# A change to a kernel

A Trainium2 kernel in raw Bass. Each change is traced through the code before it is run; then its result is given, and at the end why.

## The inputs

From the reference program:

~~~python
kernel_name = 'mk_macaron_d2_jaxref_r8_69f16f'
~~~

The reference program's inputs, by name, type and shape:

~~~text
L0_attn_x: float32 [16, 256, 128]
L0_attn_w_qkv: float32 [384, 128]
L0_attn_w_proj: float32 [128, 128]
L0_ffn_W_r: float32 [128, 128]
L0_ffn_W_k: float32 [128, 128]
L0_ffn_W_v: float32 [128, 128]
L0_ffn_mu_r: float32 [128]
L0_ffn_mu_k: float32 [128]
L1_attn_Wq: float32 [128, 128]
L1_attn_bq: float32 [128]
L1_attn_Wk: float32 [128, 128]
L1_attn_Wv: float32 [128, 128]
L1_attn_bv: float32 [128]
L1_attn_Wo: float32 [128, 128]
L1_attn_bo: float32 [128]
L1_attn_lna_w: float32 [128]
L1_attn_lnb_w: float32 [128]
L1_attn_lnc_w: float32 [8]
L1_attn_lnd_w: float32 [8]
L1_attn_lq_w: float32 [8, 8]
L1_attn_lq_b: float32 [8]
L1_attn_lk_w: float32 [8, 8]
L1_attn_lk_b: float32 [8]
L1_attn_lv_w: float32 [8, 8]
L1_attn_lv_b: float32 [8]
L1_attn_threshold: float32 []
L1_attn_temp_base: float32 []
L1_attn_factor: float32 []
L1_ffn_Wr: float32 [128, 8]
L1_ffn_br: float32 [8]
L1_ffn_W1: float32 [8, 128, 256]
L1_ffn_b1: float32 [8, 256]
L1_ffn_W2: float32 [8, 256, 128]
L1_ffn_b2: float32 [8, 128]
~~~

## The kernel

This version passes the check below. Parts that the changes do not touch are left out, as marked.

~~~python
from contextlib import ExitStack
import numpy as np
import concourse.bass as bass
from concourse import mybir
F32 = mybir.dt.float32
BF16 = mybir.dt.bfloat16
I32 = mybir.dt.int32
ALU = mybir.AluOpType
ACT = mybir.ActivationFunctionType
AX = mybir.AxisListType
P = 128
B, T, C = 16, 256, 128
H, HD = 16, 8
NT = T // P
# ... lines 15 to 17 left out
GT = GB * NT
NG = B // GB
# ... lines 20 to 25 stand in the diff
FIRST = NG - 2
ND = FIRST + AHEAD + 1
# ... lines 28 to 31 left out
QT = 4
QUADS = (SLOTS + QT - 1) // QT
MIN_SIZE, MAX_ITER = 64, 3
UP_WIN, DOWN_WIN, UP_DIFF, DOWN_DIFF = 1.1, 0.9, 0.05, 0.001
# ... lines 36 to 42 stand in the diff
SC = HD ** -0.25
INV_SQRT = HD ** -0.5
ROWS_QK = 9 * HD
ROW_WIN = ROWS_QK
ROW_MAX = ROWS_QK + 1
ROWS_P1 = ROWS_QK + 1
ROWS_P2 = ROW_MAX + 6
HP = H // 2
NGV = H // HG
PLANE = C * T
ROWS_T = 8 * HD
PARTS = (3, 3, 2)
W_Q0, W_K0, W_V0, W_P0, W_R, W_K, W_V, W_Q1, W_O1, W_K1, W_V1 = range(11)
def macaron_kernel(nc, a, out):
    ctx = ExitStack()
    with ctx:
        def sb(name, shape, dt=F32):
            return ctx.enter_context(nc.sbuf_tensor(name, shape, dt))
# ... lines 61 to 63 left out
        def head(hp, u):
            s, j = hp // 4, hp % 4
            return H // 2 + 2 * ((j + 2) % 4) + s if u else 2 * j + s
# ... lines 67 to 80 left out
        def sem(name):
            if name not in made:
                made[name] = ctx.enter_context(nc.semaphore(name))
            return made[name]
# ... lines 85 to 111 left out
        ident = sb("ident", [P, P])
        ident_b = sb("ident_b", [P, P], BF16)
# ... lines 114 to 119 stand in the diff
        pos_row = sb("pos_row", [P, T])
        pos_col = sb("pos_col", [P, NT])
# ... lines 122 to 131 left out
        mix = sb("mix", [P, 8, T])
        dy, xr, xk, er, rec, kr, ka, gated = [mix[:, i, :] for i in range(8)]
# ... lines 134 to 150 stand in the diff
        rstd_k = sb("rstd_k", [P, GT])
        qk32 = sb("qk32", [P, 2, T])
# ... lines 153 to 159 stand in the diff
        hln = sb("hln", [P, GT * H])
        hrs = sb("hrs", [P, GT * H])
# ... lines 162 to 172 left out
        s_sum = sb("s_sum", [P, NT, H])
        s_u = sb("s_u", [P, NT, H])
# ... lines 175 to 239 left out
        ahead_b = k_const[:, 0:P]
# ... lines 241 to 246 left out
        ps_q = pb("ps_q", [P, 2, 512])
        ps_k = pb("ps_k", [P, 2, 512])
        ps_o = pb("ps_o", [P, 2, 512])
# ... lines 250 to 255 stand in the diff
        scr_k = nc.dram_tensor("scr_k", (B, 3 * PLANE), BF16, kind="Internal").ap()
# ... lines 257 to 263 left out
        def on_all(src, dims):
            return bass.AP(src.tensor, 0, [[0, P]] + dims)
        def col(j):
            return cols[:, j:j + 1]
# ... lines 268 to 275 stand in the diff
            if isinstance(j, int):
# ... lines 277 to 300 left out
        def within(n, low, high):
            return not isinstance(n, int) or low <= n <= high
# ... lines 303 to 312 left out
        def mix2(b):
            return place(mix_order, 2, b, (2, 6))
# ... lines 315 to 385 left out
        def _(sp):
# ... lines 387 to 418 left out
            sp.wait_ge(sem("consts"), MASK_CONSTS)
# ... lines 420 to 428 left out
            def hold():
                sp.sem_inc(sem("held"), 1)
# ... lines 431 to 483 left out
            def fast_operands(f, b, p, half):
                sp.wait_ge(sem("fast_scores"), (f + B - 1) * HP)
# ... lines 486 to 529 left out
            sp.sem_inc(sem("fast_parts_out"), 32)
            sp.sem_inc(sem("K_out"), 48 * GB)
            sp.sem_inc(sem("parts_out"), 16)
            sp.sem_inc(sem("k_parts_out"), 48)
            def causal_operands(f, p, half):
# ... lines 535 to 540 left out
                if not isinstance(f, int) or f >= 2:
                    sp.wait_ge(sem("fast_scores"), (f - 1) * HP)
# ... lines 543 to 564 left out
            sp.wait_ge(sem("consts"), CONSTS + 7)
# ... lines 566 to 628 left out
        def _(pool):
            done = [0]
            def const(ins):
                ins.then_inc(sem("consts"), 1)
                done[0] += 1
                pool.wait_ge(sem("consts"), done[0])
            def select(t, op, fill, base, pattern, step):
                const(pool.affine_select(out=t, in_=t, compare_op=op, fill=fill, base=base, pattern=pattern,
                                         channel_multiplier=step))
            const(pool.memset(ident[:, :], 0.0))
            select(ident[:, :], ALU.not_equal, 1.0, 0, [[-1, P]], 1)
# ... lines 640 to 646 stand in the diff
            for t in (block_mask, tri):
                const(pool.memset(t[:, :, :], 1.0))
            for p in range(2):
                const(pool.memset(v_st[p][:, :, :, :], 0.0))
                const(pool.memset(v_heads(p)[:, :, :, HD:HD + 1], 1.0))
            select(ident_b[:, :], ALU.not_equal, 1.0, 0, [[-1, P]], 1)
            select(mask_q[:, :], ALU.is_ge, MASKED, 0, [[0, 2], [-1, P]], 1)
            select(mask_k[:, :], ALU.is_ge, MASKED, 0, [[0, 2], [1, P]], -1)
            for j in range(3):
                select(k_const[:, :], ALU.not_equal, 1.0, -(ROW_MAX + 2 * j), [[0, T]], 1)
                select(sel_l[:, :], ALU.not_equal, 1.0, -(ROW_MAX + 2 * j + 1), [[0, P]], 1)
            def masks():
                select(block_mask[:, :, :], ALU.is_ge, 0.0, 0, [[-HD, H], [0, HD]], 1)
                select(block_mask[:, :, :], ALU.is_ge, 0.0, HD - 1, [[HD, H], [0, HD]], -1)
                select(behind[:, :], ALU.is_gt, 0.0, 0, [[-1, P]], 1)
                select(tri[:, :, :], ALU.is_gt, 0.0, 0, [[1, EXP], [-1, EXP]], 0)
                const(pool.iota(pos_row[:, :], pattern=[[1, T]], base=0, channel_multiplier=0,
                                allow_small_or_imprecise_dtypes=True))
# ... lines 665 to 673 stand in the diff
            def mix_step(i, l):
# ... lines 675 to 682 left out
            def mix_add(i, b):
                pool.wait_ge(sem("F_gated"), i + 1)
# ... lines 685 to 723 left out
            def causal_keep(n, hp):
                g, j = hp * 2 // HG, hp * 2 % HG
                pool.wait_ge(sem("fast_exp"), n * HP + hp + 1 + 2)
# ... lines 727 to 731 left out
            def causal_round(n, p, half):
# ... lines 733 to 747 left out
                if second:
                    mix_step(mix2(n - 2), norm3(n - 2))
# ... lines 750 to 753 left out
                if second:
                    mix_square(mix2(n - 2))
                    mix_gate(mix2(n - 2))
# ... lines 757 to 760 left out
                if second:
                    mix_add(mix2(n - 2), n - 2)
            pool.sem_inc(sem("F_x"), 1)
            mix_step(mix1(0), norm1(0))
            masks()
            mix_square(mix1(0))
# ... lines 767 to 773 stand in the diff
            mix_step(mix1(2), norm1(2))
# ... lines 775 to 783 left out
            ffn(mix2(B - 2), norm3(B - 2), B - 2)
            ffn(mix2(B - 1), norm3(B - 1), B - 1)
# ... lines 786 to 882 left out
            def fast_focus():
                pool.sem_inc(sem("query_t"), 1)
                pool.sem_inc(sem("fast_q_new"), B)
# ... lines 886 to 930 left out
        def _(act):
# ... lines 932 to 935 left out
            def rsqrt(pre, n, per, var, tmp, res, scale=1.0):
                act.wait_ge(named(pre, "_mom"), (n * per + per) * (2 if per > 1 else 1))
                act.activation(tmp, var, ACT.Ln, scale=scale, bias=EPS).then_inc(named(pre, "_rstd"), 1)
                act.wait_ge(named(pre, "_rstd"), before(pre, "_rstd") + n * 2 + 1)
                act.activation(res, tmp, ACT.Exp, scale=-0.5).then_inc(named(pre, "_rstd"), 1)
            def token_norm(l, mv, lnv, rstd):
                rsqrt("T", l, NT, mv[:, 0:NT, 1], lnv[:, 0:NT], rstd[:, 0:NT])
            def ffn_tokens(i, l, bank):
# ... lines 944 to 946 left out
                copy(y_t[:, 1:T + 1], MIX_BANK[bank][:, 0:T]).then_inc(sem("T_ytc"), 1)
            def ffn_hidden(i, bank):
                act.wait_ge(sem("F_rk"), i + 1)
                if not isinstance(i, int) or i:
                    act.wait_ge(sem("F_gated"), i)
# ... lines 952 to 956 left out
                act.activation(er[:, :], er[:, :], ACT.Exp, scale=-1.0).then_inc(sem("F_ln"), 1)
                act.wait_ge(sem("F_ln"), i * 3 + 2)
                act.activation(er[:, :], er[:, :], ACT.Ln, bias=1.0).then_inc(sem("F_ln"), 1)
            def ffn_sigmoid(i):
                act.wait_ge(sem("F_sum"), i + 1)
                act.activation(rec[:, :], er[:, :], ACT.Exp, scale=-1.0).then_inc(sem("F_rec"), 1)
# ... lines 963 to 967 left out
            def split(n, s):
                act.wait_ge(sem("qk32"), (n + B) * 2 + 2)
                copy(parts[:, 0:s, 0, :], qk32[:, 0:s, :]).then_inc(sem("part_hi"), 1)
                act.wait_ge(sem("part_rest"), n + B + 1)
                copy(parts[:, 0:s, 1, :], rest[:, 0:s, :]).then_inc(sem("part_mid"), 1)
            def causal_front(n, l):
# ... lines 974 to 977 left out
                copy(qk32[:, 0, :], ps_m[:, 1, 0:T], INV_SQRT).then_inc(sem("qk32"), 1)
                copy(qk32[:, 1, :], ps_m[:, 1, T:2 * T]).then_inc(sem("qk32"), 1)
                split(n, 2)
            def focus_front(n, f):
# ... lines 982 to 986 left out
                copy(qk32[:, 0, :], ps_m[:, 0, 0:T]).then_inc(sem("qk32"), 2)
                split(n, 1)
            def maxima(n, causal):
                if causal:
                    act.wait_ge(sem("ml_m"), n + 1)
                    act.activation(ml[:, :, 1, :], ml[:, :, 0, :], ACT.Exp, bias=-CLIP).then_inc(sem("ml_l"), 1)
# ... lines 993 to 998 left out
            def exps(n, causal):
                w = 3 * P if causal else 2 * T
                for h in range(H):
# ... lines 1002 to 1005 left out
                    act.activation(e_buf[g % 2][:, h % HG, 0:w], ps_k[:, h % 2, 0:w], ACT.Exp)\
# ... lines 1007 to 1011 left out
            def evacuate(n, g):
                act.wait_ge(sem("values_done"), n * (H // HG) + g + 1 + 2)
                copy(o_sb[:, g, :], ps_o[:, g % 2, (g // 2) * T:(g // 2 + 1) * T]).then_inc(sem("o_evac"), 1)
# ... lines 1015 to 1017 left out
            def causal_parts(f):
                act.wait_ge(sem("G_qk"), f + 1)
                copy(qk32[:, 0, :], ps_m[:, 0, 0:T], INV_SQRT).then_inc(sem("qk32"), 1)
                copy(qk32[:, 1, :], ps_m[:, 0, T:2 * T]).then_inc(sem("qk32"), 1)
                act.wait_ge(sem("qk32"), f * 2 + 2)
# ... lines 1023 to 1030 stand in the diff
                    act.wait_ge(sem("fast_v"), f)
                copy(v_tok[:, :, :, :].rearrange("p t h d -> p (t h d)"), ps_m[:, 0, 0:T]).then_inc(sem("G_vc"), 1)
            def causal_exps(n, hp):
# ... lines 1034 to 1036 left out
                act.wait_ge(sem("fast_scores"), n * HP + hp + 1)
                act.activation(e_buf[g % 2][:, hp * 2 % HG:hp * 2 % HG + 2, 0:3 * P], ps_k[:, :, 0:3 * P],
                               ACT.Exp, bias=SHIFT).then_inc(sem("fast_exp"), 1)
            def evacuate_heads(n):
                act.wait_ge(sem("fast_values"), n * NGV + NGV + 2)
                act.wait_ge(sem("fast_o_t"), n + 1)
# ... lines 1043 to 1049 stand in the diff
            def causal_out(b):
                act.wait_ge(sem("A_ott"), b + 1)
                copy(o_t[:, :], ps_m[:, 1, 0:T]).then_inc(sem("A_otc"), 1)
            def causal_round(n, p, half):
                before, first, second, ahead = within(n, 1, B), within(n, 0, B - 4), within(n, 2, B), within(n, 0, B - 3)
# ... lines 1055 to 1064 stand in the diff
                    ffn_hidden(mix1(n + 3), 0)
                causal_exps(n, 3)
                if second:
                    ffn_tokens(mix2(n - 2), norm3(n - 2), 1)
# ... lines 1069 to 1073 left out
                if isinstance(n, int) and n == B - 2:
# ... lines 1075 to 1080 left out
                if second:
                    ffn_hidden(mix2(n - 2), 1)
# ... lines 1083 to 1105 left out
            def mix_logits(m, pre="M"):
                act.wait_ge(named(pre, "_lmax"), before(pre, "_lmax") + turn(m) + 1)
                to = lexp_s[part((m - ND) // 2)][:, m % 2 * GT:m % 2 * GT + GT, :] if chosen(m) else lexp[:, 0:GT, :]
                act.activation(to, eq_[:, :, 0, :], ACT.Exp).then_inc(named(pre, "_lexp"), 1)
# ... lines 1110 to 1114 left out
            def hidden(m, e):
                act.wait_ge(sem("M_out"), m * EXP + tiles_past(m, QUADS) + e + 1)
                for f in range(NF):
                    j = e * NF + f
                    act.wait_ge(sem("M_h"), m * EXP * NF + tiles_past(m, SLOTS) + j + 1)
                    bank = (ps_q, ps_k)[j % 4 // 2][:, j % 2, :]
# ... lines 1121 to 1189 left out
            def pair_exps(n, hp):
# ... lines 1191 to 1193 left out
                act.wait_ge(sem("fast_scores"), (n + B) * HP + hp + 1)
                act.activation(e_buf[g % 2][:, hp * 2 % HG:hp * 2 % HG + 2, :], (ps_q, ps_k)[hp % 2][:, :, :],
                               ACT.Exp).then_inc(sem("fast_exp"), 1)
# ... lines 1197 to 1265 left out
            act.sem_inc(sem("exp_done"), 2)
            act.sem_inc(sem("M_relu"), 4)
            act.sem_inc(sem("fast_exp"), 2)
            act.sem_inc(sem("fast_evac"), 1)
            act.sem_inc(sem("G_vc"), 1)
# ... lines 1271 to 1299 left out
            act.activation(temps[:, Q_SC, :], temps[:, T_LN, :], ACT.Exp, scale=-0.5).then_inc(sem("setup_scalar"), 1)
# ... lines 1301 to 1385 left out
        def _(pe):
# ... lines 1387 to 1394 left out
            def ffn_hidden(i, bank):
                pe.wait_ge(sem("F_mix"), i * 2 + 2)
                bank = MIX_BANK[bank]
# ... lines 1398 to 1400 left out
                mm(bank[:, 0:T], w_t[:, W_K, :], xk[:, :], start=True, stop=True).then_inc(sem("F_rk"), 1)
# ... lines 1402 to 1412 left out
            def causal_front(n, l):
# ... lines 1414 to 1417 left out
                for t in range(NT):
                    last = mm(ps_o[:, 0, t * P:(t + 1) * P], z_t[:, t * P:(t + 1) * P], w_t[:, W_V0, :],
# ... lines 1420 to 1425 left out
            def values_front(f):
                pe.wait_ge(sem("qk32"), f * 2 + 2)
                for t in range(NT):
# ... lines 1429 to 1455 stand in the diff
                for u in range(2):
                    h, o = head(hp, u), ps_k[:, u, :]
                    mm(o[:, 0:P], k[0:ROWS_P1, h, P:2 * P], q[0:ROWS_P1, h, P:2 * P], start=True, stop=True)
                    last = mm(o[:, P:3 * P], k[0:ROWS_P1, h, 0:P], q[0:ROWS_P1, h, :], start=True, stop=True)
                last.then_inc(sem("fast_scores"), 1)
            def causal_values(n, p, g):
                pe.wait_ge(sem("causal_kept"), n * HP + (g + 1) * HG // 2)
# ... lines 1463 to 1465 left out
                for kt in range(NT):
                    for j in range(HG):
                        h = in_group(g, j)
                        at, low = VW * column_tile(h), h // (H // 2) * T
                        if kt:
                            last = mm(ps_o[at:at + VW, 0, low + P:low + T], v_st[p][:, kt, h, :], e_buf[g % 2][:, j, 0:P],
                                      start=False, stop=True, tile_position=(0, at), skip_group_check=True)
                        else:
                            last = mm(ps_o[at:at + VW, 0, low:low + T], v_st[p][:, kt, h, :],
                                      e_buf[g % 2][:, j, P:3 * P], start=g == 0, stop=False, tile_position=(0, at),
                                      skip_group_check=True)
                last.then_inc(sem("fast_values"), 1)
            def sums_t():
                for t in range(NT):
# ... lines 1480 to 1492 stand in the diff
                    last = tr(ps_m[:, 1, t * P:(t + 1) * P], o_tok[:, t, :, :].rearrange("p h d -> p (h d)"))
# ... lines 1494 to 1500 left out
            def value_sums(n, p):
                if not isinstance(n, int) or n >= 1:
# ... lines 1503 to 1509 left out
            def causal_round(n, p, half):
                before, first, second, ahead = within(n, 1, B), within(n, 0, B - 4), within(n, 2, B), within(n, 0, B - 3)
                b = n - 1
                for hp in range(HP):
                    row_scores(n, p, half, hp)
                    causal_scores(n, p, hp)
# ... lines 1516 to 1523 stand in the diff
                    elif hp == 1:
                        if isinstance(n, int) and n == B - 1:
# ... lines 1526 to 1528 left out
                    elif hp == 2:
                        if first:
                            ffn_hidden(mix1(n + 3), 0)
# ... lines 1532 to 1540 stand in the diff
                            ffn_out(mix1(n + 3), 0)
                    elif hp == 4:
# ... lines 1543 to 1545 left out
                    elif hp == 5:
                        if before:
                            causal_project(b)
                        if ahead:
                            if first:
                                pe.wait_ge(sem("F_gated"), mix1(n + 3) + 1)
# ... lines 1552 to 1554 left out
                        if second:
                            ffn_hidden(mix2(n - 2), 1)
                    elif hp == 6:
# ... lines 1558 to 1583 left out
            def maxima_scores(n, p, causal):
                pe.wait_ge(sem("operands_in"), n * 64 + 64)
                q, k = q_st[p], k_st[p]
                for h in range(H):
                    pe.wait_ge(sem("max_done"), n * H + h + 1)
                    o = ps_q[:, h % 2, :]
                    if causal:
                        mm(o[:, P:3 * P], ident_b[:, :], mask_q[:, :], start=True, stop=False, skip_group_check=True)
                        mm(o[:, 0:2 * P], q[0:ROWS_P1, h, P:2 * P], k[0:ROWS_P1, h, :], start=False, stop=False,
                           skip_group_check=True)
# ... lines 1594 to 1608 left out
            def products(n, p, causal):
# ... lines 1610 to 1633 left out
                for h in range(H):
                    pe.wait_ge(sem("exp_done"), n * H + h + 1)
                    o = ps_k[:, h % 2, :]
                    if causal:
                        mm(o[:, 0:2 * P], ident_b[:, :], mask_k[:, :], start=True, stop=False, skip_group_check=True)
                        mm(o[:, 0:P], k[0:ROWS_P2, h, P:2 * P], q[0:ROWS_P2, h, P:2 * P], start=False, stop=False,
                           skip_group_check=True)
                        last = mm(o[:, P:3 * P], k[0:ROWS_P2, h, 0:P], q[0:ROWS_P2, h, :], start=False, stop=True,
                                  skip_group_check=True)
# ... lines 1643 to 1704 left out
            def hidden(m, u, e):
                for f in range(NF):
                    j = e * NF + f
                    pe.wait_ge(sem("M_relu"), m * EXP * NF + tiles_past(m, SLOTS) + j + 1)
                    bank = (ps_q, ps_k)[j % 4 // 2][:, j % 2, :]
# ... lines 1710 to 1727 left out
            def key_product(g, w, free, at):
                pe.wait_ge(sem(free), at)
# ... lines 1730 to 1836 left out
            def pair_scores(n, p, half, hp):
                pe.wait_ge(sem("fast_exp"), (n + B) * HP + hp + 1)
                if hp == 0:
                    pe.wait_ge(sem(f"fast_operands_in_{p}"), half * 128 + 128 - B // 2 * 64)
                bank = (ps_q, ps_k)[hp % 2]
                for t in range(NT):
                    for u in range(2):
                        at, h = slice(64 * u, 64 * u + ROWS_T), head(hp, u) % HP
                        last = mm(bank[:, u, t * T:(t + 1) * T], k_st[p][at, h, t * P:(t + 1) * P], q_st[p][at, h, :],
                                  start=True, stop=True, tile_position=(64 * u, 0))
                last.then_inc(sem("fast_scores"), 1)
            def fast_values(n, p, g):
                pe.wait_ge(sem("fast_exp"), (n + B) * HP + (g + 1) * HG // 2 + 2)
# ... lines 1850 to 1852 left out
                for kt in range(NT):
                    for j in range(HG):
                        h = in_group(g, j)
                        at, low = VW * column_tile(h), h // (H // 2) * T
                        last = mm(ps_o[at:at + VW, p, low:low + T], v_st[p][:, kt, h, :],
                                  e_buf[g % 2][:, j, kt * T:(kt + 1) * T], start=g == 0 and kt == 0, stop=kt == NT - 1,
                                  tile_position=(0, at), skip_group_check=True)
                last.then_inc(sem("fast_values"), 1)
            def back_tokens(n, b, it):
                pe.wait_ge(sem("fast_evac"), n + B + 1 + 1)
# ... lines 1863 to 1869 stand in the diff
                    last = tr(ps_m[:, 1, t * P:(t + 1) * P], o_tok[:, t, :, :].rearrange("p h d -> p (h d)"))
# ... lines 1871 to 1877 left out
            def change_sum(it, bank):
                pe.wait_ge(sem("d_total"), it + 1)
                mm(ps_m[:, bank, 0:1], ones[:, :], dtot[:, :], start=True, stop=True).then_inc(sem("d_sum"), 1)
            def fast_focus():
                last_group(lambda g, u: mixture(g, u, 0, True, True, more=lambda g, e: ahead(0, g, e)))
                for it in range(MAX_ITER):
                    final = it == MAX_ITER - 1
                    def body(n, b, p, half):
                        first = isinstance(b, int) and b == 0
# ... lines 1887 to 1992 left out
            pe.sem_inc(sem("operands_free"), 2)
            pe.sem_inc(sem("values_done"), 2)
            pe.sem_inc(sem("M_out"), 2)
            pe.sem_inc(sem("fast_values"), 2)
# ... lines 1997 to 2004 left out
            pe.wait_ge(sem("F_gated"), mix1(0) + 1)
            tokens_t("T", norm1(2), y, MIX_BANK[2], NT)
# ... lines 2007 to 2013 stand in the diff
            pe.wait_ge(sem("setup_vector"), 1)
# ... lines 2015 to 2018 left out
            tokens_t("T", norm2(1), y, ps_m[:, 0, :], NT)
# ... lines 2020 to 2026 stand in the diff
                .then_inc(sem("setup_tensor"), 1)
            mm(ps_q[:, 1, 0:P], bv_rep[:, :], block_w[:, 2, :], start=True, stop=True)\
                .then_inc(sem("setup_tensor"), 1)
            pe.wait_ge(sem("setup_scalar"), 5)
            pe.wait_ge(sem("F_gated"), mix1(2) + 1)
            causal_steps(pe, causal_round)
            causal_values(B - 1, 1, NGV - 1)
            pe.wait_ge(sem("F_gated"), mix2(B - 3) + 1)
            tokens_t("T", norm3(B - 2), y_b, MIX_BANK[1], NT)
            causal_back(B - 1)
            ffn_hidden(mix2(B - 2), 1)
            ffn_out(mix2(B - 2), 1)
# ... lines 2039 to 2041 left out
            mm(ps_m[:, 0, 0:1], ones[:, :], safe[:, 0:1], start=True, stop=True).then_inc(sem("setup_tensor"), 1)
            pe.wait_ge(sem("F_gated"), mix2(B - 2) + 1)
# ... lines 2044 to 2095 left out
            def tile_out(c, i, e):
                j, r, k, t = c * SLOTS + i, order_in(c) * SLOTS + i, c * QUADS + i // QT, i % QT
                if t == 0:
                    own = order_in(c) * QUADS + i // QT
                    pe.wait_ge(sem("M_comb"), past("M_comb", c, part(c) * QUADS + max(own - 1, 0)))
# ... lines 2101 to 2108 left out
            def ahead(k, g, e):
# ... lines 2110 to 2118 left out
                if (g, e) == (1, 1):
                    pe.wait_ge(sem("consts"), CONSTS + 8)
# ... lines 2121 to 2134 left out
            def tiles(k):
                first = CHUNKS[k][0]
                pe.wait_ge(sem("D_slots"), first * 2 + 1)
                at = []
# ... lines 2139 to 2168 left out
        def _(dve):
            tt, ts, stt, red = dve.tensor_tensor, dve.tensor_scalar, dve.scalar_tensor_tensor, dve.tensor_reduce
# ... lines 2171 to 2181 left out
            def hold():
                dve.sem_inc(sem("held"), 1)
# ... lines 2184 to 2202 left out
            def mix_inputs(i):
                dve.wait_ge(sem("F_dy"), i + 1)
                stt(xr[:, :], dy[:, :], col(MU_R), y_t[:, 0:T], ALU.mult, ALU.add).then_inc(sem("F_mix"), 1)
                stt(xk[:, :], dy[:, :], col(MU_K), y_t[:, 0:T], ALU.mult, ALU.add).then_inc(sem("F_mix"), 1)
            def mix_gated(i, bank):
# ... lines 2208 to 2210 left out
                stt(gated[:, :], MIX_BANK[bank][:, 0:T], 0.5, rec[:, :], ALU.mult, ALU.mult).then_inc(sem("F_gated"), 1)
# ... lines 2212 to 2217 left out
            def causal_front(n, l, p, b):
                hold()
                layernorm("T", l, of_x(b), of(y), NT)
                dve.wait_ge(sem("G_v"), n + B + 1)
# ... lines 2222 to 2247 stand in the diff
                dve.wait_ge(sem("v_sums_c"), b + 1)
                dve.wait_ge(sem("fast_o_t"), b + 1 + 1)
                hold()
                tt(s_sum[:, :, :], BACK_HEADS[:, :, :, HD], low_behind[:, :].unsqueeze(2).broadcast_to([P, NT, H]), ALU.add)
                stt(o_tok[:, :, :, :], vs[:, 0:NT, :, :], LOW, BACK_HEADS[:, :, :, 0:HD], ALU.mult, ALU.add)\
# ... lines 2253 to 2261 stand in the diff
                s(stt(s_den[:, :, :], s_u[:, :, :], P_EPS * T, s_sum[:, :, :], ALU.mult, ALU.add))
# ... lines 2263 to 2297 left out
            def causal_round(n, p, half):
                before, first, second, ahead = within(n, 1, B), within(n, 0, B - 4), within(n, 2, B), within(n, 0, B - 3)
                b = n - 1
# ... lines 2301 to 2308 stand in the diff
                    mix_stats(0, 0)
# ... lines 2310 to 2313 left out
                row_maxima(n, 2)
# ... lines 2315 to 2318 left out
                row_maxima(n, 3)
                if before:
                    causal_normalise(b)
                if isinstance(n, int) and n == B - 2:
                    mix_norm(0, 0, "M", y2)
                row_maxima(n, 4)
                if isinstance(n, int) and n == B - 1:
# ... lines 2326 to 2416 left out
            def mix_ranks(m, pre="M"):
# ... lines 2418 to 2439 left out
                own = part((m - ND) // 2)
# ... lines 2441 to 2499 left out
            def key_keys(g):
# ... lines 2501 to 2507 left out
                red(hvar[:, :], heads(sqr, GT), AX.X, ALU.add).then_inc(sem("K_mom"), 1)
# ... lines 2509 to 2613 left out
            def query_deviations(f, src):
# ... lines 2615 to 2620 left out
                red(hvar[:, 0:NT * H], heads(sqr, NT), AX.X, ALU.add).then_inc(sem("query_mom"), 1)
# ... lines 2622 to 2636 left out
            def focus_back(n, f, b, it):
# ... lines 2638 to 2652 left out
                if it == 0:
                    hold()
                    red(dsum[:, bass.ds(b, 1)], ot, AX.X, ALU.add, apply_absolute_value=True).then_inc(sem("d_part"), 1)
# ... lines 2656 to 2667 left out
                else:
                    ts(o_prev[:, :], heads_out[:, b, :], c1(DONE), None, ALU.mult).then_inc(sem("d_diff"), 1)
                    dve.wait_ge(sem("d_diff"), B * 2 + b + 1)
                    stt(ot, ot, c1(KEEP), o_prev[:, :], ALU.mult, ALU.add).then_inc(sem("O_o"), 1)
# ... lines 2672 to 2692 left out
            def evacuate_heads(n, p):
                dve.wait_ge(sem("fast_values"), (n + B) * NGV + NGV + 2)
                dve.wait_ge(sem("fast_o_t"), n + B + 1)
                hold()
                dve.tensor_copy(o_sb[:, 0:2, :], ps_o[:, p, :].rearrange("p (r t) -> p r t", r=2)).then_inc(sem("fast_evac"), 1)
            def normalise(n, it):
                dve.wait_ge(sem("fast_q_new"), n + B if it < MAX_ITER - 1 else (MAX_ITER - 1) * B + B)
                dve.wait_ge(sem("fast_o_t"), n + B + 1 + 1)
                hold()
                dve.reciprocal(s_rec[:, :, :], BACK_HEADS[:, :, :, HD]).then_inc(sem("focus_norm"), 1)
# ... lines 2703 to 2709 left out
            def change(n, b, it):
# ... lines 2711 to 2722 left out
                else:
                    ts(o_prev[:, :], heads_out[:, b, :], c1(DONE), None, ALU.mult).then_inc(sem("d_diff"), 1)
                    dve.wait_ge(sem("d_diff"), B + b + 1)
                    stt(ot, ot, c1(KEEP), o_prev[:, :], ALU.mult, ALU.add).then_inc(sem("O_o"), 1)
# ... lines 2727 to 2733 left out
            def fast_focus():
                dve.sem_inc(sem("fast_hi"), 1)
                dve.sem_inc(sem("O_x"), 1)
# ... lines 2737 to 2839 left out
            def link(ins):
                ins.then_inc(sem("control"), 1)
                step_at[0] += 1
                dve.wait_ge(sem("control"), step_at[0])
# ... lines 2844 to 2896 left out
            dve.sem_inc(sem("max_done"), 2)
            dve.sem_inc(sem("clamp_done"), 2)
            dve.sem_inc(sem("K_hi"), 1)
            dve.sem_inc(sem("M_comb"), 2)
            dve.sem_inc(sem("o_evac"), 2)
# ... lines 2902 to 2917 left out
            dve.wait_ge(sem("consts"), MASK_CONSTS)
# ... lines 2919 to 2924 left out
            dve.wait_ge(sem("F_rk"), mix1(1) + 1)
# ... lines 2926 to 2932 stand in the diff
            for j in range(3):
# ... lines 2934 to 2937 left out
            for row in (block_w[:, 0, :], block_w[:, 1, :], rows[:, R_LQ, :], rows[:, R_LK, :]):
                per = row.rearrange("p (h d) -> p h d", h=H)
                link(red(hvar[:, 0:H], per, AX.X, ALU.add))
                link(stt(per, hvar[:, 0:H].unsqueeze(2).broadcast_to([P, H, HD]), -1.0 / HD, per, ALU.mult, ALU.add))
# ... lines 2942 to 2954 stand in the diff
            back_normed(B - 2)
            mix_inputs(mix2(B - 2))
# ... lines 2957 to 2959 left out
            mix_gated(mix2(B - 2), 1)
            link(red(safe[:, 1:2], top[:, :], AX.X, ALU.max))
            link(ts(safe[:, 0:1], safe[:, 1:2], MAX_SAFE, None, ALU.is_le))
            link(tt(corr2[:, :, :].rearrange("p h d -> p (h d)"), w_t[:, W_V0, :], w_t[:, W_V0, :], ALU.mult))
# ... lines 2964 to 2973 stand in the diff
            dve.wait_ge(sem("setup_tensor"), 8)
            link(ts(c1(T0), ps_m[:, 0, 0:1], float(P) - 0.5, None, ALU.is_lt))
# ... lines 2976 to 2978 left out
            mix_inputs(mix2(B - 1))
            mix_gated(mix2(B - 1), 1)
# ... lines 2981 to 2997 left out
            def tile_experts(c):
                s = Steps("M_step", STEP_AT["tile", c], 9)
                w, own = CT * EXP, part(c)
# ... lines 3001 to 3026 left out
                ts(expert[c], owner[own], float(EXP - 1), None, ALU.min).then_inc(sem("D_slots"), 1)
                s.end()
            def slot_numbers(c):
                s = Steps("M_step", STEP_AT["slot", c], 6)
                at, lane, tile = slot_i[part(c)]
# ... lines 3032 to 3043 left out
            def slot_weights(c):
                s = Steps("M_step", STEP_AT["weight", c], 6)
                own, share = part(c), weigh[part(c)]
# ... lines 3047 to 3091 left out
            def ahead(k, g, e):
# ... lines 3093 to 3104 left out
                if (g, e) == (1, 1):
                    dve.wait_ge(sem("consts"), CONSTS + 8)
# ... lines 3107 to 3195 left out
~~~

## The check

Each version is built for the chip and then run in the instruction-level simulator with its race detector on. The run must end, and the outputs must be finite and agree with the reference within bounds. A version can fail by a data race, a semaphore race, a deadlock, NaN or inf, wrong values, a read of memory that it has not written, or a refusal by the build. The simulator fills memory that was never written with NaN and refuses most reads of bytes that still belong to an earlier tile.

## Change 1, to the kernel above

~~~diff
--- before.py
+++ after.py
@@ -20,6 +20,8 @@
 HG = 4
 VW = 32
 OW = VW // 2
+RH = P // 2
+SEGS = 5
 CB = 4
 CT = CB * NT
 AHEAD = 3
@@ -36,7 +38,7 @@
 EPS = 1e-5
 CLIP, DEN_EPS, P_EPS = 100.0, 1e-6, 1e-8
 MASKED = -1.0e30
-MAX_SAFE, CLIP_SAFE, V_SAFE = 55.0, 80.0, 60.0
+MAX_SAFE, V_SAFE = 55.0, 60.0
 SHIFT = 18.0
 LOW = float(np.exp(np.float64(SHIFT - CLIP)))
 SAFE = 60.0
@@ -114,6 +116,7 @@
         ones = sb("ones", [P, P])
         ones_b = sb("ones_b", [P, T], BF16)
         mask_q = sb("mask_q", [P, 2 * P], BF16)
+        mask_d = sb("mask_d", [P, 2, RH], BF16)
         mask_k = sb("mask_k", [P, 2 * P], BF16)
         sel_l = sb("sel_l", [P, P], BF16)
         k_const = sb("k_const", [P, T], BF16)
@@ -134,17 +137,15 @@
         z_t = sb("z_t", [P, GT * P])
         v_tok = sb("v_tok", [P, NT, H, HD])
         vs = sb("vs", [P, 3, H, HD])
-        mx = sb("mx", [P, H, 3])
-        rmax = sb("rmax", [P, NT, H])
-        emax = sb("emax", [P, NT, H])
+        mx = sb("mx", [P, HP, 2, SEGS])
+        rmax = sb("rmax", [P, NT, 2, HP])
+        emax = sb("emax", [P, NT, 2, HP])
         low_behind = sb("low_behind", [P, NT])
-        qk_max = sb("qk_max", [H, B, 2])
-        qk_bound = sb("qk_bound", [H, B])
         top = sb("top", [P, B])
+        bottom = sb("bottom", [P, B])
         safe = sb("safe", [P, 4])
         redo = sb("redo", [P, 1], I32)
         behind = sb("behind", [P, P])
-        head_sum = sb("head_sum", [P, H], BF16)
         st_k = sb("st_k", [P, GT, 6])
         mv_k = sb("mv_k", [P, GT, 2])
         lnv_k = sb("lnv_k", [P, GT])
@@ -153,7 +154,6 @@
         rest = sb("rest", [P, 2, T])
         parts = sb("parts", [P, 2, 3, T], BF16)
         cen = sb("cen", [P, GT, H, HD])
-        squares = sb("squares", [P, 2 * T], BF16)
         sqr = sb("sqr", [P, GT, H, HD])
         nrm = sb("nrm", [P, GT, HD, H])
         hvar = sb("hvar", [P, GT * H])
@@ -250,6 +250,7 @@
         ps_m = pb("ps_m", [P, 2, 512])
         MIX_BANK = [ps_m[:, 0, :], ps_o[:, 1, :], ps_k[:, 1, :], ps_o[:, 0, :]]
         SQUARES = [ps_m[:, 1, :], ps_k[:, 1, :], ps_o[:, 0, :]]
+        HALVES = (((3, 4), ((0, 3), (4, 0))), ((1, 4), ((0, 1), (2, 2))))
         BACK = ps_m[:, 1, :]
         BACK_HEADS = BACK.rearrange("p (t h w) -> p t h w", t=NT, w=OW)
         scr_q = nc.dram_tensor("scr_q", (2, 3, PLANE), BF16, kind="Internal").ap()
@@ -268,8 +269,8 @@
         def c1(j):
             return ctl[:, j:j + 1]
         LOTS = {}
-        CONSTS = 42
-        MASK_CONSTS = CONSTS - HD
+        CONSTS = 37
+        MASK_CONSTS = CONSTS - 4
         FIRST_CONSTS = 3
         LAST = MAX_ITER * B
         def follow(n, j, by):
@@ -640,7 +641,7 @@
             const(pool.memset(y_t[:, 0:1], 0.0))
             assert done[0] == FIRST_CONSTS
             const(pool.memset(blank, 0.0))
-            for t in (ident_b, mask_q, mask_k, sel_l, k_const, head_sum):
+            for t in (ident_b, mask_q, mask_k, sel_l, k_const):
                 const(pool.memset(t[:, :], 0.0))
             for t in (ones, ones_b, behind):
                 const(pool.memset(t[:, :], 1.0))
@@ -665,9 +666,11 @@
                 const(pool.iota(pos_col[:, :], pattern=[[P, NT]], base=0, channel_multiplier=1,
                                 allow_small_or_imprecise_dtypes=True))
                 assert done[0] == MASK_CONSTS
-            def head_sums():
-                for d in range(HD):
-                    select(head_sum[:, :], ALU.not_equal, 1.0, -d * H, [[-1, H]], 1)
+            def half_masks():
+                for u in range(2):
+                    at = slice(u * RH, u * RH + RH)
+                    for i in range(2):
+                        const(pool.tensor_copy(mask_d[at, i, :], mask_q[at, at]))
                 assert done[0] == CONSTS
             def hold():
                 pool.sem_inc(sem("held"), 1)
@@ -767,7 +770,7 @@
             mix_gate(mix1(0))
             mix_step(mix1(1), norm1(1))
             mix_add(mix1(0), 0)
-            head_sums()
+            half_masks()
             mix_square(mix1(1))
             mix_gate(mix1(1))
             causal_parts(0)
@@ -1023,8 +1026,6 @@
                 act.wait_ge(sem("parts_out"), f * 16 + 16)
                 act.wait_ge(sem("k_parts_out"), f * 48 + 48)
                 copy(parts[:, :, 0, :], qk32[:, :, :]).then_inc(sem("part_hi"), 1)
-                act.activation(squares[:, :], qk32[:, :, :].rearrange("p s t -> p (s t)"), ACT.Square)\
-                    .then_inc(sem("qk_squares"), 1)
             def causal_values(f):
                 act.wait_ge(sem("G_v"), f + 1)
                 if not isinstance(f, int) or f >= 1:
@@ -1043,7 +1044,7 @@
                 copy(o_sb[:, 0:2, :], ps_o[:, 0, :].rearrange("p (r t) -> p r t", r=2)).then_inc(sem("fast_evac"), 1)
             def max_exps(n):
                 act.wait_ge(sem("row_maxima"), n + 1)
-                act.activation(emax[:, :, :], rmax[:, :, :], ACT.Exp, bias=SHIFT).then_inc(sem("max_exps"), 1)
+                act.activation(emax[:, :, :, :], rmax[:, :, :, :], ACT.Exp, bias=SHIFT).then_inc(sem("max_exps"), 1)
             def value_sums(n):
                 act.wait_ge(sem("v_sums"), n + 1)
                 copy(vs[:, :, :, :].rearrange("p s h d -> p (s h d)"), ps_m[:, 1, 0:3 * P]).then_inc(sem("v_sums_c"), 1)
@@ -1055,10 +1056,9 @@
                 causal_exps(n, 0)
                 if before:
                     evacuate_heads(n - 1)
+                    max_exps(n - 1)
                 if first:
                     ffn_tokens(mix1(n + 3), norm1(n + 3), 0)
-                if before:
-                    max_exps(n - 1)
                 causal_exps(n, 1)
                 causal_exps(n, 2)
                 if first:
@@ -1429,27 +1429,22 @@
                     last = mm(ps_m[:, 0, t * P:(t + 1) * P], z_t[:, t * P:(t + 1) * P], w_t[:, W_V0, :],
                               start=True, stop=True)
                 last.then_inc(sem("G_v"), 1)
-            def squared_lengths(f):
-                pe.wait_ge(sem("qk_squares"), f + 1)
-                if isinstance(f, int) and f in (1, 2):
-                    pe.wait_ge(sem("qk_longest"), f)
-                elif not isinstance(f, int) or f >= 4:
-                    pe.wait_ge(sem("F_gated"), mix2(f - 4) + 1)
-                elif f == 3:
-                    pe.wait_ge(sem("qk_longest"), f)
-                mm(ps_o[0:H, 1, :], head_sum[:, :], squares[:, :], start=True, stop=True).then_inc(sem("qk_lengths"), 1)
             def row_scores(n, p, half, hp):
                 if hp == 0:
                     pe.wait_ge(sem(f"fast_operands_in_{p}"), half * 64 + 64)
                 q, k = q_st[p], k_st[p]
-                for u in range(2):
-                    h, o = head(hp, u), ps_q[:, u, :]
-                    pe.wait_ge(sem("row_max"), n * H + hp * 2 + u + 1)
-                    mm(o[:, P:3 * P], ident_b[:, :], mask_q[:, :], start=True, stop=False, skip_group_check=True)
-                    mm(o[:, 0:2 * P], q[0:ROWS_P1, h, P:2 * P], k[0:ROWS_P1, h, :], start=False, stop=False,
+                pe.wait_ge(sem("row_max"), n * HP + hp + 1)
+                for bank, (own, rows_of) in enumerate(HALVES):
+                    o = ps_q[:, bank, 0:SEGS * RH].rearrange("p (s k) -> p s k", k=RH)
+                    mm(o[:, own[0]:own[1] + 1:own[1] - own[0], :], ident_b[:, :], mask_d[:, :, :], start=True, stop=False,
                        skip_group_check=True)
-                    mm(o[:, 2 * P:3 * P], q[0:ROWS_P1, h, 0:P], k[0:ROWS_P1, h, 0:P], start=False,
-                       stop=True, skip_group_check=True).then_inc(sem("row_scores"), 1)
+                    for at, j in rows_of:
+                        for u in range(2):
+                            h = hp + u * HP
+                            last = mm(ps_q[u * RH:u * RH + RH, bank, at * RH:(at + j + 1) * RH],
+                                      q[0:ROWS_P1, h, j * RH:(j + 1) * RH], k[0:ROWS_P1, h, 0:(j + 1) * RH],
+                                      start=False, stop=True, tile_position=(0, u * RH), skip_group_check=True)
+                last.then_inc(sem("row_scores"), 1)
             def causal_scores(n, p, hp):
                 pe.wait_ge(sem("fast_exp"), n * HP + hp + 2)
                 q, k = q_st[p], k_st[p]
@@ -1480,13 +1475,20 @@
                     for r in range(2):
                         i = t * 2 + r
                         last = tr(BACK[:, i * P:(i + 1) * P], o_sb[:, r, t * P:(t + 1) * P])
-                last.then_inc(sem("fast_o_t"), 1)
+                return last
             def causal_back(b):
                 pe.wait_ge(sem("fast_evac"), b + 1 + 1)
                 if not isinstance(b, int) or b >= 1:
                     pe.wait_ge(sem("v_sums_c"), b + 1)
                 pe.wait_ge(sem("fast_o_read"), b + 1)
+                pe.wait_ge(sem("max_exps"), b + 1)
                 sums_t()
+                for s in range(2):
+                    for u in range(2):
+                        last = mm(BACK_HEADS[s * RH:s * RH + RH, :, u * HP:(u + 1) * HP, HD + 1],
+                                  ident[:, u * RH:u * RH + RH], emax[:, :, s, :], start=False, stop=True,
+                                  tile_position=(0, s * RH), skip_group_check=True)
+                last.then_inc(sem("fast_o_t"), 1)
             def causal_out(b):
                 pe.wait_ge(sem("A_o"), b + 1)
                 for t in range(NT):
@@ -1516,8 +1518,6 @@
                     if hp == 0:
                         if before:
                             causal_values(b, 1 - p, NGV - 1)
-                        if within(n, 1, B - 2):
-                            squared_lengths(n + 1)
                         if first:
                             pe.wait_ge(sem("G_vc"), n + 2 + 1 if ahead else B)
                             tokens_t("T", norm1(n + 3), y, ps_m[:, 0, :], NT)
@@ -1532,9 +1532,7 @@
                         causal_values(n, p, 0)
                     elif hp == 3:
                         if second:
-                            if within(n, 0, B - 2):
-                                pe.wait_ge(sem("qk_longest"), n + 2)
-                            else:
+                            if within(n, 3, B):
                                 pe.wait_ge(sem("F_gated"), mix2(n - 3) + 1)
                             tokens_t("T", norm3(n - 2), y_b, MIX_BANK[1], NT)
                         if first:
@@ -1863,7 +1861,7 @@
                 if it == MAX_ITER - 1:
                     pe.wait_ge(sem("O_x"), b + 1)
                 pe.wait_ge(sem("fast_o_read"), n + B + 1)
-                sums_t()
+                sums_t().then_inc(sem("fast_o_t"), 1)
             def back_out(b):
                 pe.wait_ge(sem("O_o"), b + 1)
                 for t in range(NT):
@@ -2007,7 +2005,6 @@
             values_front(0)
             ffn_out(mix1(1), 3)
             pe.wait_ge(sem("consts"), CONSTS)
-            squared_lengths(0)
             ffn_hidden(mix1(2), 2)
             pe.wait_ge(sem("vectors_in_max_out"), LOTS["vectors_in_max_out"])
             tr(ps_m[:, 1, 256:256 + EXP * NF], b1_nat[:, :], EXP * NF).then_inc(sem("setup_tensor"), 1)
@@ -2020,7 +2017,6 @@
             ffn_out(mix1(2), 2)
             queries_keys(1)
             values_front(1)
-            squared_lengths(1)
             pe.wait_ge(sem("setup_vector"), 2)
             mm(ps_q[:, 0, 0:P], w_nat[:, 9, :], block_w[:, 1, :], start=True, stop=True)
             mm(ps_q[:, 0, P:2 * P], w_nat[:, 10, :], block_w[:, 2, :], start=True, stop=True)\
@@ -2222,26 +2218,22 @@
                 dve.tensor_copy(v_heads(p)[:, :, :, 0:HD],
                                 ps_o[:, 0, 0:T].rearrange("p (a s d) -> p a s d", s=2, d=HD))\
                     .then_inc(sem("values_ready"), 1)
-            def longest(f):
-                dve.wait_ge(sem("qk_lengths"), f + 1)
-                hold()
-                red(qk_max[:, f, :], ps_o[0:H, 1, :].rearrange("p (s t) -> p s t", s=2), AX.X, ALU.max)\
-                    .then_inc(sem("qk_longest"), 1)
             def row_maxima(n, hp):
                 if hp == 0 and (not isinstance(n, int) or n >= 1):
                     dve.wait_ge(sem("row_maxima"), n)
-                for u in range(2):
-                    h = head(hp, u)
-                    dve.wait_ge(sem("row_scores"), n * H + hp * 2 + u + 1)
-                    hold()
-                    red(mx[:, h, :], ps_q[:, u, 0:3 * P].rearrange("p (c k) -> p c k", c=3), AX.X, ALU.max)\
-                        .then_inc(sem("row_max"), 1)
+                dve.wait_ge(sem("row_scores"), n * HP + hp + 1)
+                hold()
+                red(mx[:, hp, :, :], ps_q[:, :, 0:SEGS * RH].rearrange("p b (s k) -> p b s k", k=RH), AX.X, ALU.max)\
+                    .then_inc(sem("row_max"), 1)
             def all_maxima(n):
-                dve.wait_ge(sem("row_max"), n * H + H + 2)
-                hold()
-                tt(rmax[:, 1, :], mx[:, :, 0], mx[:, :, 1], ALU.max)
-                red(top[:, bass.ds(n, 1)], mx[:, :, :].rearrange("p h c -> p (h c)"), AX.X, ALU.max)
-                dve.tensor_copy(rmax[:, 0, :], mx[:, :, 2]).then_inc(sem("row_maxima"), 1)
+                dve.wait_ge(sem("row_max"), n * HP + HP + 1)
+                hold()
+                for bank, (own, rows_of) in enumerate(HALVES):
+                    for at, j in rows_of:
+                        if j:
+                            red(rmax[:, j // 2, j % 2, :], mx[:, :, bank, at:at + j + 1], AX.X, ALU.max)
+                red(top[:, bass.ds(n, 1)], mx[:, :, :, :].rearrange("p h b c -> p (h b c)"), AX.X, ALU.max)
+                dve.tensor_copy(rmax[:, 0, 0, :], mx[:, :, 0, SEGS - 1]).then_inc(sem("row_maxima"), 1)
             def causal_sums(b):
                 if within(b, 1, B):
                     dve.wait_ge(sem("A_ott"), b)
@@ -2253,9 +2245,10 @@
                     .then_inc(sem("fast_o_read"), 1)
             def causal_weights(b):
                 s = Steps("A_step", b * 6, 3)
-                dve.wait_ge(sem("max_exps"), b + 1)
+                dve.wait_ge(sem("row_maxima"), b + 1)
                 dve.wait_ge(sem("fast_o_read"), b + 1 + 1)
-                s(stt(s_u[:, :, :], emax[:, :, :], DEN_EPS, s_sum[:, :, :], ALU.mult, ALU.add))
+                red(bottom[:, bass.ds(b, 1)], rmax[:, :, :, :].rearrange("p t s h -> p (t s h)"), AX.X, ALU.min)
+                s(stt(s_u[:, :, :], BACK_HEADS[:, :, :, HD + 1], DEN_EPS, s_sum[:, :, :], ALU.mult, ALU.add))
                 s.wait()
                 hold()
                 s(ts(s_du[:, :, :], s_u[:, :, :], P_EPS, None, ALU.mult))
@@ -2301,8 +2294,6 @@
                 row_maxima(n, 0)
                 if second:
                     back_normed(n - 2)
-                if within(n, 1, B - 2):
-                    longest(n + 1)
                 row_maxima(n, 1)
                 if within(n, B - 2, B - 2) and isinstance(n, int):
                     dve.wait_ge(sem("F_x"), mix2(GB - 1) + 1 + 1)
@@ -2926,7 +2917,6 @@
             mix_inputs(mix1(2))
             middle_norm(1)
             middle_normed(1, norm1(2))
-            longest(0)
             link(dve.tensor_copy(rows[:, R_LQ:R_LND + 1, :].rearrange("p j (h d) -> p j h d", h=H),
                                  per_head[:, :, :].unsqueeze(2).broadcast_to([P, 5, H, HD])))
             dve.wait_ge(sem("setup_tensor"), 5)
@@ -2942,13 +2932,12 @@
             link(ts(rows[:, R_BQ, :], rows[:, R_BQ, :], SC, None, ALU.mult))
             link(ts(bv_rep[:, :], ones[:, :], col(BV), None, ALU.mult))
             dve.nop().then_inc(sem("setup_vector"), 1)
-            longest(1)
             dve.wait_ge(sem("setup_tensor"), 7)
             link(tt(v_bias[:, :], ps_q[:, 1, 0:P], rows[:, R_LV, :], ALU.add))
             link(dve.memset(c1(CW), float(max(min(T, 256), MIN_SIZE))))
             temperatures()
             link(ts(low_behind[:, :], pos_col[:, :], -LOW, LOW * (T - 1), ALU.mult, ALU.add))
-            dve.sem_inc(sem("row_max"), 2)
+            dve.sem_inc(sem("row_max"), 1)
             dve.sem_inc(sem("fast_o_t"), 1)
             dve.sem_inc(sem("fast_o_read"), 1)
             causal_steps(dve, causal_round)
@@ -2964,10 +2953,9 @@
             link(red(safe[:, 2:3], corr2[:, :, :].rearrange("p h d -> p (h d)"), AX.X, ALU.add))
             link(ts(safe[:, 3:4], safe[:, 2:3], V_SAFE, None, ALU.is_le))
             link(tt(safe[:, 0:1], safe[:, 0:1], safe[:, 3:4], ALU.mult))
-            link(tt(qk_bound[:, :], qk_max[:, :, 0], qk_max[:, :, 1], ALU.mult))
-            link(red(safe[0:H, 1:2], qk_bound[:, :], AX.X, ALU.max))
-            link(ts(safe[0:H, 2:3], safe[0:H, 1:2], CLIP_SAFE * CLIP_SAFE * (1.0 - 2.0 ** -6), None, ALU.is_le))
-            link(tt(safe[0:H, 0:1], safe[0:H, 0:1], safe[0:H, 2:3], ALU.mult))
+            link(red(safe[:, 1:2], bottom[:, :], AX.X, ALU.min))
+            link(ts(safe[:, 2:3], safe[:, 1:2], -MAX_SAFE, None, ALU.is_ge))
+            link(tt(safe[:, 0:1], safe[:, 0:1], safe[:, 2:3], ALU.mult))
             dve.nop().then_inc(sem("setup_vector"), 1)
             causal_add(B - 1)
             back_norm(B - 1)
~~~

### Trace

1. The diff, in order:
- Constants `RH = 64`, `SEGS = 5`; `CLIP_SAFE` goes.
- Buffers: `mask_d` is new, `mx`, `rmax` and `emax` are reshaped, `bottom` is new; `qk_max`, `qk_bound`, `head_sum` and `squares` go. `HALVES` is new.
- `CONSTS` 42 to 37, `MASK_CONSTS` now `CONSTS - 4`; `half_masks` replaces `head_sums`.
- ACT: the `Square` goes; `max_exps` is 4-D and moves ahead of `ffn_tokens`.
- PE: `squared_lengths` goes; `row_scores` packs two heads into 64-row halves of both `ps_q` banks; `sums_t` returns its last instruction; `causal_back` adds four matmuls into BACK (`ps_m` bank 1); the wait at hp 3 changes.
- DVE: `longest` goes; `row_maxima` is one reduce per hp; `all_maxima`, `causal_weights` and the `safe` links change; the `row_max` seed goes from 2 to 1.

2. Constant counts. The old `MASK_CONSTS` was 34. One memset (`head_sum`) leaves, giving 33 = 37 - 4. `half_masks` makes 2 x 2 = 4 `const` calls, giving 37. Both asserts hold. In `tensor_copy(mask_d[at, i, :], mask_q[at, at])` source and target share their partitions, and `mask_q` was finished earlier by `select`, with a wait in each `const`. PE keeps `pe.wait_ge(sem("consts"), CONSTS)` before the causal steps, so `mask_d` is written before its first read.

3. `row_scores`, bank 0: `own = (3, 4)`, slice 3:5:1, segments 3 and 4. The mask matmul with `start=True` covers all 128 partitions, clears the bank's bits and sets those of columns 192 to 319. Then (0, 3) writes columns 0 to 255 with queries 192 to 255 and keys 0 to 255; segment 3 is its diagonal. (4, 0) writes columns 256 to 319, also diagonal. Bank 1: slice 1:5:3 gives segments 1 and 4; (0, 1) ends on segment 1, (2, 2) fills 2 to 4 and ends on 4. Every diagonal meets a mask, and row u*64+r of `mask_d` keeps column c when r >= c.

4. Do the two halves disturb each other's bits? The Trainium skill's PSUM page states that bits are set per 32-partition quadrant and column. Half u=0 owns quadrants 0 and 1, u=1 owns 2 and 3. Non-diagonal columns have clear bits and are overwritten; diagonal ones add to the mask. Nothing later carries `start=True`. All 320 columns of both banks are written on all partitions.

5. Counts of `row_max`: seed 1. PE at n=0, hp=0 needs 1; hp=1 needs 2, met after the first reduce; n=1, hp=0 needs 9 = 1 + 8; n=15, hp=7 needs 128, against 1 + 127. `row_scores` has one increment per hp; DVE waits `n * HP + hp + 1`. `all_maxima` waits `n * HP + 9`, the seed plus all of round n. The old code likewise needed a reduce of hp - 1 before hp could start, so no longer cycle arises here. The setup use of `ps_q` ends before the seed increment, after DVE waits `setup_tensor` 7.

6. Shapes on DVE: the input is [128, 2, 5, 64] and the output [128, 2, 5]. One instruction reads two PSUM banks, which the skill's advanced-details page allows. `all_maxima`: j=3 reduces `mx[:, :, 0, 0:4]` into `rmax[:, 1, 1, :]`; j=1 takes `mx[:, :, 1, 0:2]` into `[0, 1]`; j=2 takes 2:5 into `[1, 0]`; the copy fills `[0, 0]` from segment 4 of bank 0. All four slices are written.

7. The matmuls in `causal_back`: out[r, t, hp] = emax[u*64+r, t, s, hp], placed at token t*128+s*64+r and head u*8+hp. The producer put query half j = 2t+s of head hp+u*HP at exactly that place. What lies in column 9 beforehand? `v_st` is zeroed and only columns 0 to 8 of each head view are shown written, so the transposed value is 0. Whether the transposes left a bit set (0 + emax) or clear (overwrite), the result is emax. Quadrants are split by s and columns by u, so the four do not overlap.

8. Ordering of `emax` and `rmax`. In `causal_round` ACT writes `emax` for b in `max_exps(b)`, right after `evacuate_heads(b)`, which waits `fast_o_t` at b+1: the seed plus backs 0 to b-1. The previous PE read is therefore done. PE waits `max_exps` at b+1 before reading. DVE drops that wait, but `causal_sums(b)` waits `fast_o_t` at b+2, whose increment follows the matmuls that waited for `max_exps`; ACT's read of `rmax` is then finished before `all_maxima` of the next round, as far as the printed order shows.

9. Does the late read of BACK lose its protection? `fast_o_read` is incremented in `causal_sums`, yet `causal_weights` reads `BACK_HEADS[:, :, :, HD + 1]` after it. The next `causal_back` waits on `fast_o_read` alone among DVE's signals. However, `causal_out(b)` stands between on PE and starts with `pe.wait_ge(sem("A_o"), b + 1)`; the normalisation that depends on `s_den` comes after the column read. The call sites of `causal_out` and the wait in `value_sums` are in left-out lines; the printed lines show no writer that slips between. The `stt` has one PSUM input, the other being `s_sum` in SBUF, which is legal.

10. The removed waits. `squared_lengths` guarded `ps_o` bank 1. At hp 3 the new code waits `F_gated` for `mix2(n - 3) + 1`, the ordering that `squared_lengths(n + 1)` carried in its `f >= 4` branch. At n=2 no earlier mix2 exists, and PE passed `F_gated` for `mix1(2)` before the loop. The moved `max_exps` needs only `row_maxima` of the round before; no printed wait of that round depends on the `ffn_tokens` behind it.

11. `bottom`: column b is written in `causal_weights(b)`, which waits `row_maxima` at b+1. Column 15 must be written before `link(red(safe[:, 1:2], bottom[:, :], ...))`. The three left-out lines before `mix_gated(mix2(B - 2), 1)` have room for the last sums, weights and normalise, and `causal_add(B - 1)` after the links needs their result. The test `>= -MAX_SAFE` only chooses the path. `sums_t().then_inc` in `back_tokens` keeps that increment, and `causal_back` has exactly one.

12. Forecast. No certain fault was found. The riskiest new access is the read of column 9 after `fast_o_read`; the `A_o` wait in `causal_out` closes it. What remains is left-out code: the final `max_exps` on ACT, `value_sums`, and any other user of the reshaped buffers. A pass is expected.

Verdict before the run: it passes the check (chance of passing: 77 in 100).

### Result

The version passed the check. It also gave the right result on a Trainium2 chip.

## Why change 1 passed

A near version failed with a data race:

~~~text
PsumBankConflict: PSUM bank conflict (core 0): PE WRITE(ps_m) and the earlier PE WRITE(ps_m) both use PSUM bank 7, partitions 0-31, and nothing orders them: the earlier instruction is PE instruction #246 and engine PE is only synchronized with PE instructions through #227. PSUM collision: two Tensor Engine matmuls from different row tiles (stationary operands at SBUF partitions 0 and 64, tiling mode 64x64) write the same PSUM bank quadrant (partitions 0-63 and 0-63) without ordering. The PE array runs different row tiles of one tiling mode concurrently; on trn2 this is NRT error 1004 (PSUM_COLLISION) at 4 or more fp32 columns per matmul and silently wrong sums at 1-2 columns.
[cut]
~~~

From that version to this one:

~~~diff
--- before.py
+++ after.py
@@ -1057,8 +1057,7 @@
                 if before:
                     evacuate_heads(n - 1)
+                    max_exps(n - 1)
                 if first:
                     ffn_tokens(mix1(n + 3), norm1(n + 3), 0)
-                if before:
-                    max_exps(n - 1)
                 causal_exps(n, 1)
                 causal_exps(n, 2)
@@ -1483,12 +1482,11 @@
                     pe.wait_ge(sem("v_sums_c"), b + 1)
                 pe.wait_ge(sem("fast_o_read"), b + 1)
+                pe.wait_ge(sem("max_exps"), b + 1)
                 sums_t()
-                pe.wait_ge(sem("max_exps"), b + 1)
                 for s in range(2):
                     for u in range(2):
-                        at = slice(u * RH, u * RH + RH)
-                        last = mm(BACK_HEADS[s * RH:s * RH + RH, :, u * HP:(u + 1) * HP, HD + 1], ident[at, at],
-                                  emax[at, :, s, :], start=False, stop=True, tile_position=(u * RH, s * RH),
-                                  skip_group_check=True)
+                        last = mm(BACK_HEADS[s * RH:s * RH + RH, :, u * HP:(u + 1) * HP, HD + 1],
+                                  ident[:, u * RH:u * RH + RH], emax[:, :, s, :], start=False, stop=True,
+                                  tile_position=(0, s * RH), skip_group_check=True)
                 last.then_inc(sem("fast_o_t"), 1)
             def causal_out(b):
~~~

The most fragile place is the group of four matmuls that `causal_back` adds after `sums_t()`. All four write into `BACK_HEADS`, that is `ps_m` bank 1, and nothing on PE separates them.

The near version took the operands `ident[at, at]` and `emax[at, :, s, :]` with `tile_position=(u * RH, s * RH)`. For one `s`, `u = 0` and `u = 1` then ran from row tiles 0 and 64 into the same partitions of one bank. The message names exactly that: stationary operands at SBUF partitions 0 and 64, tiling mode 64x64, both writing partitions 0-63. The PSUM page of the Trainium skill gives the same rule: different row tiles may not access one bank at the same time, and software must order them.

This version contracts over all 128 partitions: `ident[:, u * RH:u * RH + RH]`, `emax[:, :, s, :]`, `tile_position=(0, s * RH)`. Each matmul has the single row tile 0, and the 64 chosen identity columns select the rows of half `u`. The two column tiles write disjoint partitions, which the skill allows in one bank. `row_scores` likewise stays at row 0 with `tile_position=(0, u * RH)`.

The near diff also moves `max_exps` and its wait; its message does not concern those lines.

The trace in hindsight. The forecast was right, but the trace missed the deciding check. Step 7 came closest: "Quadrants are split by s and columns by u, so the four do not overlap" shows disjoint bytes, while the rule is about row tiles sharing a bank; the closing fact is `tile_position=(0, s * RH)`, row tile 0 in all four. Step 12 called the column 9 read "the riskiest new access"; the near run places the risk in the matmuls.

Step 4 answered the bits question, not the row tiles of `row_scores`, which also stay at 0. Steps 9, 11 and 12 leaned on left-out lines: the call of `causal_out`, the last `causal_weights`, the final `max_exps` and `value_sums`. The pass settles those doubts for the check. The recounted 37, 33 and 128 hold.

To carry over. When a change adds small matmuls into one PSUM bank, compare the row part of their tile positions as well as the bytes: different row tiles of one tiling mode writing the same bank quadrant need ordering even for disjoint columns.
